# A change to a kernel

A Trainium2 kernel in Tile. Each change is traced through the code before it is run; then its result is given, and at the end why.

## The inputs

From the reference program:

~~~python
kernel_name = 'mk_seq_postln_d1_jaxref_r4_9e87a6'
_drawn_inputs = setup_inputs
def setup_inputs(seed: int=0):
    np.random.seed(seed)
    _w = jnp.asarray
    def _L0_attn_setup():
        import jax, jax.numpy as jnp
        import numpy as np
        B, T, C = (64, 64, 256)
        N_HEAD, HEAD_SIZE, KV_RANK = (16, 64, 128)
        BLOCK_SIZE = 64
        key = jax.random.key(seed)
        ks = jax.random.split(key, 5)
        HD = N_HEAD * HEAD_SIZE
        def init(k, shape):
            fan_in = shape[0]
            bound = 1.0 / np.sqrt(fan_in)
            return jax.random.uniform(k, shape, jnp.float32, -bound, bound)
        return {'x': jax.random.normal(ks[0], (B, T, C), jnp.float32), 'w_kv_down': init(ks[1], (C, KV_RANK)), 'w_kv_up': init(ks[2], (KV_RANK, 2 * HD)), 'w_q': init(ks[3], (C, HD)), 'w_out': init(ks[4], (HD, C))}
    _L0_attn_in = _L0_attn_setup()
    def _L0_ffn_setup():
        import jax, jax.numpy as jnp
        import numpy as np
        DIM = 256
        NUM_EXPERTS = 8
        HIDDEN = 1024
        CAP_FACTOR = 2.0
        B, S = (4, 512)
        key = jax.random.key(seed)
        ks = jax.random.split(key, 6)
        scale_r = 1.0 / np.sqrt(DIM)
        scale_1 = 1.0 / np.sqrt(DIM)
        scale_2 = 1.0 / np.sqrt(HIDDEN)
        return {'x': jax.random.normal(ks[0], (B, S, DIM), dtype=jnp.float32), 'router_w': jax.random.uniform(ks[1], (NUM_EXPERTS, DIM), jnp.float32, -scale_r, scale_r), 'w1': jax.random.uniform(ks[2], (NUM_EXPERTS, DIM, HIDDEN), jnp.float32, -scale_1, scale_1), 'b1': jax.random.uniform(ks[3], (NUM_EXPERTS, HIDDEN), jnp.float32, -scale_1, scale_1), 'w2': jax.random.uniform(ks[4], (NUM_EXPERTS, HIDDEN, DIM), jnp.float32, -scale_2, scale_2), 'b2': jax.random.uniform(ks[5], (NUM_EXPERTS, DIM), jnp.float32, -scale_2, scale_2)}
    _L0_ffn_in = _L0_ffn_setup()
    _d = {'L0_attn_x': _L0_attn_in['x'], 'L0_attn_w_kv_down': _L0_attn_in['w_kv_down'], 'L0_attn_w_kv_up': _L0_attn_in['w_kv_up'], 'L0_attn_w_q': _L0_attn_in['w_q'], 'L0_attn_w_out': _L0_attn_in['w_out'], 'L0_ffn_router_w': _L0_ffn_in['router_w'], 'L0_ffn_w1': _L0_ffn_in['w1'], 'L0_ffn_b1': _L0_ffn_in['b1'], 'L0_ffn_w2': _L0_ffn_in['w2'], 'L0_ffn_b2': _L0_ffn_in['b2']}
    _x0 = _d['L0_attn_x']
    _d['L0_attn_x'] = jax.random.normal(jax.random.fold_in(jax.random.key(seed), 1), (8, 1024, 256), dtype=_x0.dtype)
    del _x0
    return _d
def setup_inputs(seed=0):
    import zlib
    import numpy as np
    out = dict(_drawn_inputs(seed))
    spreads = {}
    factors = {'L0_attn_w_kv_down': 3.317,
     'L0_attn_w_kv_up': 3.225,
     'L0_attn_w_q': 8.0,
     'L0_attn_w_out': 3.342,
     'L0_ffn_b1': 8.0,
     'L0_ffn_b2': 8.0}
    for name, (base, spread) in spreads.items():
        noise = np.random.default_rng([zlib.crc32(name.encode()), seed]).standard_normal(out[name].shape)
        drawn = base * np.exp(spread * noise) if base else spread * noise
        out[name] = jnp.asarray(drawn.astype(out[name].dtype))
    for name, factor in factors.items():
        out[name] = (out[name] * factor).astype(out[name].dtype)
    return out
~~~

## The kernel

This version passes the check below.

~~~python
import math
import numpy as np
import concourse.bacc as bacc
import concourse.bass as bass
import concourse.tile as tile
from concourse import mybir
from concourse.bass import ts
from concourse.bass_isa import ReduceOp
from concourse.bass_utils import run_bass_kernel_spmd
from concourse.masks import make_identity
from concourse._compat import with_exitstack
F32 = mybir.dt.float32
F32R = mybir.dt.float32r
F16 = mybir.dt.float16
BF16 = mybir.dt.bfloat16
I32 = mybir.dt.int32
AF = mybir.ActivationFunctionType
ALU = mybir.AluOpType
AX = mybir.AxisListType
PSUM = bass.MemoryType.PSUM
DRAM = bass.MemoryType.DRAM
P = 128
EPS = 1e-5
TCKW = {}
EB = 5
EB1 = 3
DLY = 7
HI_DVE = ()
HI_POOL = ()
AB = 4
FQ = -4
KAT = (11, 12)
QAT = (13, 14)
TOK_AT = 2
BB = 4
P16B = (2, 2)
PTB = (2, 3)
ORDER = (0, 4, 1, 5, 2, 6, 3, 7)
class Split:
    def __init__(self, hi, lo):
        self.hi, self.lo = hi, lo
    def __getitem__(self, key):
        return Split(self.hi[key], self.lo[key])
def mm3(nc, out, w, x, first=True, last=True):
    nc.tensor.matmul(out, lhsT=w.hi, rhs=x.hi, start=first, stop=False)
    nc.tensor.matmul(out, lhsT=w.hi, rhs=x.lo, start=False, stop=False)
    nc.tensor.matmul(out, lhsT=w.lo, rhs=x.hi, start=False, stop=last)
@with_exitstack
def attention_phase(ctx, tc, x, w_down, w_up, w_q, w_out, router_w, x1_d, acc_d, cst):
    nc = tc.nc
    NB, T, C = x.shape
    R = w_down.shape[1]
    HD = w_q.shape[1]
    D = 64
    NPAIR = HD // P
    NQ = T // P
    NCK = C // P
    NG = NQ // 2
    E = router_w.shape[0]
    LN_P = 15 * math.log(2.0)
    wp = ctx.enter_context(tc.tile_pool(name="wp", bufs=1))
    sb = ctx.enter_context(tc.tile_pool(name="sb", bufs=2))
    sm = ctx.enter_context(tc.tile_pool(name="sm", bufs=2))
    ps_s = ctx.enter_context(tc.tile_pool(name="ps_s", bufs=2, space=PSUM))
    ps_y = ctx.enter_context(tc.tile_pool(name="ps_y", bufs=1, space=PSUM))
    ps_m = ctx.enter_context(tc.tile_pool(name="ps_m", bufs=2, space=PSUM))
    ident = cst["ident"]
    mask = wp.tile([P, T], BF16, tag="mask", name="mask")
    nc.gpsimd.memset(mask, 0.0)
    nc.gpsimd.affine_select(
        mask[:, T - P :], mask[:, T - P :], pattern=[[-1, P]], compare_op=ALU.is_ge, fill=1e30, base=0, channel_multiplier=1
    )
    wmax = wp.tile([P, 1], F32, tag="wmax", name="wmax")
    def split_weight(name, src, rows, cols, step):
        hi = wp.tile([P, rows, cols], F32R, tag=name + "h", name=name + "h")
        lo = wp.tile([P, rows, cols], F32R, tag=name + "l", name=name + "l")
        for r in range(rows):
            for c in range(0, cols, step):
                t = sb.tile([P, step], F32, tag="e", name=f"{name}_{r}_{c}", bufs=EB)
                nc.sync.dma_start(t, src[ts(r, P), c : c + step])
                nc.vector.tensor_copy(hi[:, r, c : c + step], t)
                nc.vector.tensor_tensor(lo[:, r, c : c + step], t, hi[:, r, c : c + step].bitcast(F32), ALU.subtract)
        return Split(hi, lo)
    wd = split_weight("wd", w_down, NCK, R, R)
    dram = ctx.enter_context(tc.tile_pool(name="wdram", bufs=1, space=DRAM))
    NGR = NPAIR // 2
    wqk_d = [dram.tile([P, 2, 3, P], F32R, tag=f"wqk{p}", name=f"wqk_d{p}") for p in range(NPAIR)]
    wo_d = [dram.tile([P, 2, C], F32R, tag=f"wo{p}", name=f"wo_d{p}") for p in range(NPAIR)]
    wv_d = [dram.tile([P, 2, 256], F32R, tag=f"wv{g}", name=f"wv_d{g}") for g in range(NGR)]
    wmaxs = wp.tile([P, NGR], F32, tag="wmaxs", name="wmaxs")
    def store_split(dst, srcs, name, mx=None):
        n = sum(w for _, w in srcs)
        t = sb.tile([P, n], F32, tag="e", name="ws" + name, bufs=EB)
        o = 0
        for src, w in srcs:
            nc.sync.dma_start(t[:, o : o + w], src)
            o += w
        hl = sb.tile([P, 2, n], F32R, tag="A", name="wh" + name, bufs=AB)
        nc.scalar.copy(hl[:, 0, :], t)
        nc.vector.tensor_tensor(hl[:, 1, :], t, hl[:, 0, :].bitcast(F32), ALU.subtract)
        if mx is not None:
            nc.vector.tensor_reduce(mx, t, AX.X, ALU.max, apply_absolute_value=True)
        nc.gpsimd.dma_start(dst.rearrange("p s n -> p (s n)").bitcast(F32), hl.rearrange("p s n -> p (s n)").bitcast(F32))
    for p in range(NPAIR):
        srcs = [(w_q[ts(c, P), ts(p, P)], P) for c in range(NCK)] + [(w_up[:, ts(p, P)], P)]
        store_split(wqk_d[p].rearrange("p s k n -> p s (k n)"), srcs, f"qk{p}")
        store_split(wo_d[p], [(w_out[ts(p, P), :], C)], f"o{p}")
        if p % 2 == 0:
            g = p // 2
            store_split(wv_d[g], [(w_up[:, HD + g * 256 : HD + (g + 1) * 256], 256)], f"v{g}", wmaxs[:, g : g + 1])
    def fetch(d, tag, shape, name):
        t = sb.tile(shape, F32R, tag=tag, name=name)
        r = "p s k n -> p (s k n)" if len(shape) == 4 else "p s n -> p (s n)"
        nc.scalar.dma_start(t.rearrange(r).bitcast(F32), d.rearrange(r).bitcast(F32))
        return Split(t[:, 0], t[:, 1])
    def fetch_qk(b, p, st):
        st["wqk", p] = fetch(wqk_d[p], "wqk", [P, 2, 3, P], f"wqk{b}_{p}")
    def fetch_o(b, p, st):
        st["wo", p] = fetch(wo_d[p], "wo", [P, 2, C], f"wo{b}_{p}")
    def fetch_v(b, g, st):
        st["wv", g] = fetch(wv_d[g], "wv", [P, 2, 256], f"wv{b}_{g}")
    rwT = wp.tile([P, NCK, E], F32, tag="rwT", name="rwT")
    rw_sb = sb.tile([E, C], F32, tag="e", name="rw_sb", bufs=EB)
    nc.sync.dma_start(rw_sb, router_w)
    for c in range(NCK):
        pt = ps_m.tile([P, 512], F32, tag="m", name=f"rwt{c}")
        nc.tensor.transpose(pt[:, :E], rw_sb[:, ts(c, P)], ident[:E, :E])
        nc.vector.tensor_copy(rwT[:, c, :], pt[:, :E])
    nc.vector.tensor_reduce(wmax, wmaxs, AX.X, ALU.max)
    wmax_all = wp.tile([P, 1], F32, tag="wmax_all", name="wmax_all")
    nc.gpsimd.partition_all_reduce(wmax_all, wmax, channels=P, reduce_op=ReduceOp.max)
    def load_x(b, st):
        st["xT"] = Split(
            sb.tile([P, NCK, T], F32R, tag="xTh", name=f"xTh{b}", bufs=1),
            sb.tile([P, NCK, T], F32R, tag="xTl", name=f"xTl{b}", bufs=1),
        )
        st["lat"] = Split(
            sb.tile([P, T], F32R, tag="lath", name=f"lath{b}", bufs=1),
            sb.tile([P, T], F32R, tag="latl", name=f"latl{b}", bufs=1),
        )
    def unit_x(b, st, n):
        xt = sb.tile([P, 4, C], F32, tag="e", name=f"xt{b}_{n}", bufs=EB)
        nc.scalar.dma_start(xt, x[b, ts(n, 512), :].rearrange("(t p) c -> p t c", p=P))
        for c in range(NCK):
            pt = ps_m.tile([P, 512], F32, tag="m", name=f"xp{b}_{n}_{c}")
            for j in range(4):
                nc.tensor.transpose(pt[:, ts(j, P)], xt[:, j, ts(c, P)], ident)
            hi = st["xT"].hi[:, c, ts(n, 512)]
            nc.scalar.copy(hi, pt)
            nc.vector.tensor_tensor(st["xT"].lo[:, c, ts(n, 512)], pt, hi.bitcast(F32), ALU.subtract)
    def unit_lat(b, st, n):
        pl = ps_m.tile([P, 512], F32, tag="m", name=f"pl{b}_{n}")
        for c in range(NCK):
            mm3(nc, pl, wd[:, c, :], st["xT"][:, c, ts(n, 512)], c == 0, c == NCK - 1)
        hi = st["lat"].hi[:, ts(n, 512)]
        nc.scalar.copy(hi, pl)
        nc.vector.tensor_tensor(st["lat"].lo[:, ts(n, 512)], pl, hi.bitcast(F32), ALU.subtract)
    def scales(b, st):
        lm = sm.tile([P, 1], F32, tag="lm", name=f"lm{b}")
        nc.vector.tensor_reduce(lm, st["lat"].hi.bitcast(F32), AX.X, ALU.max, apply_absolute_value=True)
        lma = sm.tile([P, 1], F32, tag="lma", name=f"lma{b}")
        nc.gpsimd.partition_all_reduce(lma, lm, channels=P, reduce_op=ReduceOp.max)
        bound = sm.tile([P, 1], F32, tag="bound", name=f"bound{b}")
        nc.vector.tensor_scalar(bound, lma, wmax_all, float(R), ALU.mult, ALU.mult)
        nc.vector.tensor_scalar(bound, bound, 2.0**-90, 2.0**90, ALU.max, ALU.min)
        nc.vector.tensor_single_scalar(bound.bitcast(I32), bound.bitcast(I32), 0x7F800000, ALU.bitwise_and)
        vs = sm.tile([P, 1], F32, tag="vs", name=f"vs{b}")
        nc.vector.tensor_scalar(vs.bitcast(I32), bound.bitcast(I32), -1.0, float((254 + 14) << 23), ALU.mult, ALU.add)
        ys = sm.tile([P, 1], F32, tag="ys", name=f"ys{b}")
        nc.vector.tensor_scalar(ys.bitcast(I32), vs.bitcast(I32), -1.0, float(254 << 23), ALU.mult, ALU.add)
        st["vs"], st["ys"] = vs, ys
    def unit_v(b, g, st, t):
        if t == 0:
            st["v", g] = sb.tile([P, NQ, 4, P], F16, tag="v", name=f"v{b}_{g}")
        v = st["v", g]
        pv = ps_m.tile([P, 2, 256], F32, tag="m", name=f"pv{b}_{g}_{t}")
        for j in range(2):
            mm3(nc, pv[:, j, :], st["lat"][:, ts(t + j, P)], st["wv", g])
        src = pv.rearrange("p b (h d) -> p (b h) d", h=4)
        hi = v[:, t : t + 2, :, 0:D].rearrange("p b h d -> p (b h) d")
        lo = v[:, t : t + 2, :, D:P].rearrange("p b h d -> p (b h) d")
        nc.scalar.activation(hi, src, AF.Copy, scale=st["vs"])
        nc.vector.scalar_tensor_tensor(lo, src, st["vs"], hi, ALU.mult, ALU.subtract)
    def own(h):
        return slice(h * D, h * D + D)
    def other(h):
        return slice(D - h * D, 2 * D - h * D)
    def unit_q(b, p, st, n):
        if n == 0:
            st["A", p] = [sb.tile([P, T], F32R, tag="A", name=f"A{b}_{p}_{h}", bufs=AB) for h in range(2)]
        A = st["A", p]
        s = ts(n, 512)
        pq = ps_m.tile([P, 512], F32, tag="m", name=f"pq{b}_{p}_{n}")
        for c in range(NCK):
            mm3(nc, pq, st["wqk", p][:, c, :], st["xT"][:, c, s], c == 0, c == NCK - 1)
        for h in range(2):
            nc.scalar.activation(A[h][own(h), s], pq[own(h), :], AF.Copy, scale=-0.125)
            nc.vector.scalar_tensor_tensor(
                A[h][other(h), s], pq[own(h), :], -0.125, A[h][own(h), s].bitcast(F32), ALU.mult, ALU.subtract
            )
    def unit_k(b, p, st, n):
        if n == 0:
            st["B", p] = [sb.tile([P, T], F32R, tag="B", name=f"B{b}_{p}_{h}", bufs=BB) for h in range(2)]
            st["kl", p] = sb.tile([P, T], F32R, tag="kl", name=f"kl{b}_{p}")
        B, kl = st["B", p], st["kl", p]
        s = ts(n, 512)
        pk = ps_m.tile([P, 512], F32, tag="m", name=f"pk{b}_{p}_{n}")
        mm3(nc, pk, st["wqk", p][:, 2, :], st["lat"][:, s])
        for h in range(2):
            nc.scalar.copy(B[h][own(h), s], pk[own(h), :])
            nc.vector.tensor_tensor(kl[own(h), s], pk[own(h), :], B[h][own(h), s].bitcast(F32), ALU.subtract)
            nc.scalar.dma_start(B[h][other(h), s].bitcast(F32), B[h][own(h), s].bitcast(F32))
    def probs(tag, i, name, bufs):
        big = i >= NQ // 2
        t = sb.tile([P, 4 * P * (NQ if big else NQ // 2)], F16, tag=f"{tag}{big}", name=f"{tag}{name}_{i}", bufs=bufs[big])
        return t[:, : 4 * P * (i + 1)].rearrange("p (h k s c) -> p h k s c", h=2, s=2, c=P)
    def scores(b, p, h, i, st):
        A, B, kl = st["A", p][h], st["B", p][h], st["kl", p]
        big = i >= NQ // 2
        if h == 0:
            st["p16", i] = probs("p16", i, f"{b}_{p}", P16B)
            if i == ORDER[0]:
                st["rs", p] = sm.tile([P, NQ, 2], F32, tag="rs", name=f"rs{b}_{p}")
        p16 = st["p16", i]
        nk = (i + 1) * P
        u = f"{b}_{p}_{h}_{i}"
        S = ps_s.tile([P, T if big else 512], F32, tag="S2" if big else "S1", name=f"S{u}", bufs=2 if big else 1)
        cs = [slice(c, min(c + 512, nk)) for c in range(0, nk, 512)]
        for c in cs:
            nc.tensor.matmul(S[:, c], lhsT=A[:, ts(i, P)], rhs=B[:, c], start=True, stop=False)
        for c in cs:
            nc.tensor.matmul(S[:, c], lhsT=A[own(h), ts(i, P)], rhs=kl[own(h), c], start=False, stop=True)
        m = sm.tile([P, 2], F32, tag="stat", name=f"stat{u}", bufs=6)
        rs = st["rs", p][:, ORDER.index(i), h : h + 1]
        e = sb.tile([P, T if big else 512], F32, tag="e" if big else "e1", name=f"e{u}", bufs=EB if big else EB1)
        nc.vector.tensor_tensor_reduce(
            out=e[:, :nk], in0=S[:, :nk], in1=mask[:, T - nk :], scale=1.0, scalar=3e38, op0=ALU.add, op1=ALU.min, accum_out=m[:, 0:1]
        )
        nc.vector.tensor_scalar(m[:, 1:2], m[:, 0:1], LN_P, None, ALU.add)
        nc.scalar.activation(e[:, :nk], e[:, :nk], AF.Exp, bias=m[:, 1:2], scale=-1.0, accum_out=rs)
        hi, lo = p16[:, h, :, 0, :], p16[:, h, :, 1, :]
        eb = e[:, :nk].rearrange("p (k c) -> p k c", c=P)
        if (i, h) in HI_POOL:
            nc.gpsimd.tensor_scalar(hi, eb, 1.0, 1.0, ALU.mult, ALU.mult)
        elif (i, h) in HI_DVE:
            nc.vector.tensor_copy(hi, eb)
        else:
            nc.scalar.copy(hi, eb)
        nc.gpsimd.tensor_tensor(lo, eb, hi, ALU.subtract)
        if h == 1:
            pT = probs("pT", i, f"{b}_{p}", PTB)
            st["pT", i] = pT
            nc.sync.dma_start_transpose(pT.rearrange("p h k s q -> p (h k s) q"), p16.rearrange("p h k s c -> p (h k s c)"))
    def values(b, p, i, st):
        v = st["v", p // 2]
        pT = st["pT", i]
        n = ORDER.index(i) % 4
        if n == 0:
            st["py"] = ps_y.tile([P, 512], F32, tag="y", name=f"py{b}_{p}_{i}")
        py = st["py"][:, ts(n, P)]
        for kb in range(i + 1):
            for s, d in ((0, 0), (0, D), (1, 0)):
                for h in range(2):
                    nc.tensor.matmul(
                        py[own(h), :],
                        lhsT=v[:, kb, (p % 2) * 2 + h, d : d + D],
                        rhs=pT[:, h, kb, s, :],
                        start=kb == 0 and (s, d) == (0, 0),
                        stop=kb == i and s == 1,
                    )
    def unit_r(b, p, st, f):
        r = sm.tile([P, NQ], F32, tag="r", name=f"r{b}_{p}_{f}")
        nc.vector.reciprocal(r, st["rs", p][:, ts(f, 4), :].rearrange("p s h -> p (s h)"))
        rb = sb.tile([P, 512], F32, tag="rb", name=f"rb{b}_{p}_{f}", bufs=1)
        rb3 = rb.rearrange("p (n d) -> p n d", d=D)
        nc.gpsimd.tensor_scalar(rb3, r.unsqueeze(2).to_broadcast([P, NQ, D]), 1.0, 1.0, ALU.mult, ALU.mult)
        pr = ps_m.tile([P, 512], F32, tag="m", name=f"pr{b}_{p}_{f}")
        for j in range(4):
            nc.tensor.transpose(pr[:, ts(j, P)], rb[:, ts(j, P)], ident)
        R = sb.tile([P, 512], F32, tag="R", name=f"R{b}_{p}_{f}", bufs=1)
        nc.scalar.copy(R, pr)
        st["R", f] = R
    def unit_y(b, p, st, f):
        y = sb.tile([P, 512], F32, tag="Y", name=f"Y{b}_{p}_{f}", bufs=1)
        nc.vector.tensor_tensor(y, st["py"], st["R", f], ALU.mult)
        s = Split(
            sb.tile([P, 512], F32R, tag="yh", name=f"yh{b}_{p}_{f}"),
            sb.tile([P, 512], F32R, tag="yl", name=f"yl{b}_{p}_{f}"),
        )
        nc.gpsimd.tensor_scalar(s.hi, y, 1.0, 1.0, ALU.mult, ALU.mult)
        nc.gpsimd.tensor_tensor(s.lo, y, s.hi.bitcast(F32), ALU.subtract)
        st["y", f] = s
    def unit_out(b, p, st, f, t):
        if p == 0 and f == 0 and t == 0:
            st["acc"] = sb.tile([P, NQ, C], F32, tag="acc", name=f"acc{b}", bufs=1)
            nc.scalar.dma_start(st["acc"], x[b].rearrange("(t p) c -> p t c", p=P))
        y = st["y", f]
        po = ps_m.tile([P, 2, C], F32, tag="m", name=f"po{b}_{p}_{f}_{t}")
        for j in range(2):
            mm3(nc, po[:, j, :], y[:, ts(t + j, P)], st["wo", p])
        i0, i1 = ORDER[f * 4 + t : f * 4 + t + 2]
        acc = st["acc"][:, i0 : i1 + 1 : i1 - i0, :]
        nc.vector.scalar_tensor_tensor(acc, po, st["ys"], acc, ALU.mult, ALU.add)
    def finish(b, st):
        acc = st["acc"]
        layer_norm(nc, sm, acc, f"a{b}")
        nc.sync.dma_start(x1_d[b][1:, 0:C].rearrange("(t p) c -> p t c", p=P), acc)
        nc.scalar.dma_start(acc_d[b][1:, :].rearrange("(t p) c -> p t c", p=P), acc)
        x1T = [sb.tile([P, T], F32, tag="e", name=f"x1T{b}_{c}", bufs=EB) for c in range(NCK)]
        for c in range(NCK):
            for n in range(T // 512):
                pt = ps_m.tile([P, 512], F32, tag="m", name=f"x1p{b}_{c}_{n}")
                for j in range(4):
                    nc.tensor.transpose(pt[:, ts(j, P)], acc[:, 4 * n + j, ts(c, P)], ident)
                nc.scalar.copy(x1T[c][:, ts(n, 512)], pt)
        pl = ps_m.tile([P, NQ, E], F32, tag="m", name=f"logit{b}")
        for t in range(NQ):
            for c in range(NCK):
                nc.tensor.matmul(pl[:, t, :], lhsT=x1T[c][:, ts(t, P)], rhs=rwT[:, c, :], start=c == 0, stop=c == NCK - 1)
        mx = sm.tile([P, NQ], F32, tag="rmx", name=f"rmx{b}")
        nc.vector.tensor_reduce(mx, pl, AX.X, ALU.max)
        g = sm.tile([P, NQ, E], F32, tag="rg", name=f"rg{b}")
        nc.vector.tensor_tensor(g, pl, mx.unsqueeze(2).to_broadcast([P, NQ, E]), ALU.subtract)
        nc.scalar.activation(g, g, AF.Exp)
        nc.vector.tensor_reduce(mx, g, AX.X, ALU.add)
        nc.vector.reciprocal(mx, mx)
        G = cst["G"][:, :, ts(b, E)]
        nc.vector.tensor_tensor(G, g, mx.unsqueeze(2).to_broadcast([P, NQ, E]), ALU.mult)
        nc.sync.dma_start(x1_d[b][1:, C : C + E].rearrange("(t p) c -> p t c", p=P), G)
    states = [dict() for _ in range(NB)]
    todo = {}
    def at(step, f, *a):
        todo.setdefault(step, []).append((f, a))
    NS = 2 * NQ
    for b in range(NB):
        st = states[b]
        base = (b * NPAIR) * NS
        pre = lambda k: -100 + k if b == 0 else base - NS + k
        at(pre(-1), load_x, b, st)
        for n in range(T // 512):
            at(pre(2 * n), unit_x, b, st, n)
            at(pre(4 + n), unit_lat, b, st, n)
        at(pre(7), scales, b, st)
        for p in range(NPAIR):
            s0 = base + p * NS
            pre = lambda k: -90 + k if s0 == 0 else s0 - NS + k
            at(pre(FQ), fetch_qk, b, p, st)
            for n in range(T // 512):
                at(pre(KAT[n]), unit_k, b, p, st, n)
                at(pre(QAT[n]), unit_q, b, p, st, n)
            if p % 2 == 0:
                at(pre(8), fetch_v, b, p // 2, st)
                for t in range(0, NQ, 2):
                    at(s0 + 1 + t // 2, unit_v, b, p // 2, st, t)
            at(s0 + NS - 6, fetch_o, b, p, st)
            for f in range(2):
                s1 = s0 + f * 8 + 8
                at(s1, unit_r, b, p, st, f)
                at(s1 + DLY, unit_y, b, p, st, f)
                for t in range(0, 4, 2):
                    at(s1 + DLY + 1 + t // 2, unit_out, b, p, st, f, t)
        at(base + NPAIR * NS + DLY + 6, finish, b, st)
    total = NB * NPAIR * NS
    for s in range(min(todo), max(todo) + 1):
        if 0 <= s < total:
            b, r = divmod(s, NPAIR * NS)
            p, r = divmod(r, NS)
            scores(b, p, r % 2, ORDER[r // 2], states[b])
        d = s - DLY
        if 0 <= d < total and d % 2 == 1:
            b, r = divmod(d, NPAIR * NS)
            p, r = divmod(r, NS)
            values(b, p, ORDER[r // 2], states[b])
        for f, a in todo.get(s, []):
            f(*a)
def layer_norm(nc, sm, x, name):
    n = x.shape[1]
    mv = sm.tile([P, n, 2], F32, tag="lnmv", name="lnmv" + name)
    for t in range(n):
        st = sm.tile([P, 6], F32, tag="lnst", name=f"lnst{name}_{t}")
        nc.vector.bn_stats(st, x[:, t, :])
        nc.vector.bn_aggr(mv[:, t, :], st)
    v = sm.tile([P, n], F32, tag="lnv", name="lnv" + name)
    nc.vector.tensor_scalar(v, mv[:, :, 1], EPS, None, ALU.add)
    r = sm.tile([P, n], F32, tag="lnr", name="lnr" + name)
    nc.vector.tensor_single_scalar(r.bitcast(I32), v.bitcast(I32), 1, ALU.logical_shift_right)
    nc.vector.tensor_scalar(r.bitcast(I32), r.bitcast(I32), -1.0, float(0x5F3759DF), ALU.mult, ALU.add)
    t = sm.tile([P, n], F32, tag="lnt", name="lnt" + name)
    for _ in range(4):
        nc.vector.tensor_tensor(t, r, r, ALU.mult)
        nc.vector.tensor_tensor(t, t, v, ALU.mult)
        nc.vector.tensor_scalar(t, t, -0.5, 1.5, ALU.mult, ALU.add)
        nc.vector.tensor_tensor(r, r, t, ALU.mult)
    for k in range(n):
        nc.vector.tensor_scalar(x[:, k, :], x[:, k, :], mv[:, k, 0:1], r[:, k : k + 1], ALU.subtract, ALU.mult)
@with_exitstack
def route_phase(ctx, tc, cst, NB, E, capacity):
    nc = tc.nc
    G, pos, X = cst["G"], cst["pos"], cst["X"]
    NQ = G.shape[1]
    BE = NB * E
    wk = ctx.enter_context(tc.tile_pool(name="wk", bufs=1))
    ps = ctx.enter_context(tc.tile_pool(name="ps_r", bufs=1, space=PSUM))
    ones = wk.tile([P, P], F16, tag="ones", name="ones")
    nc.gpsimd.memset(ones, 1.0)
    tri = wk.tile([P, P], F16, tag="tri", name="tri")
    nc.gpsimd.memset(tri, 1.0)
    nc.gpsimd.affine_select(tri, tri, pattern=[[1, P]], compare_op=ALU.is_gt, fill=0.0, base=0, channel_multiplier=-1)
    row = wk.tile([P, NQ], F32, tag="row", name="row")
    nc.gpsimd.iota(row, pattern=[[P, NQ]], base=1, channel_multiplier=1, allow_small_or_imprecise_dtypes=True)
    def over(a, n):
        return a.unsqueeze(1).to_broadcast([P, NQ, n])
    def count(ge, n, name):
        c = ps.tile([P, n], F32, tag="cnt" + name, name="cnt" + name)
        for t in range(NQ):
            nc.tensor.matmul(c, lhsT=ones, rhs=ge[:, t, :], start=t == 0, stop=t == NQ - 1)
        return c
    HALF = BE // 2
    halves = [slice(k * HALF, (k + 1) * HALF) for k in range(2)]
    thr = wk.tile([P, BE], F32, tag="thr", name="thr")
    nc.vector.memset(thr, 0.0)
    cand = wk.tile([P, BE], F32, tag="cand", name="cand")
    ok = wk.tile([P, BE], I32, tag="ok", name="ok")
    ge = wk.tile([P, NQ, BE], F16, tag="ge", name="ge")
    for bit in range(29, -1, -1):
        for k, s in enumerate(halves):
            nc.vector.tensor_single_scalar(cand[:, s].bitcast(I32), thr[:, s].bitcast(I32), 1 << bit, ALU.bitwise_or)
            nc.vector.tensor_tensor(ge[:, :, s], G[:, :, s], over(cand[:, s], HALF), ALU.is_ge)
            c = count(ge[:, :, s], HALF, str(k))
            nc.vector.tensor_single_scalar(ok[:, s], c, float(capacity), ALU.is_ge)
            nc.vector.copy_predicated(thr[:, s], ok[:, s], cand[:, s])
    def prefix(z, name):
        r = ps.tile([P, NQ, BE], F32, tag="pre", name=name, bufs=2)
        nc.tensor.matmul(r, lhsT=tri, rhs=z[:, 1:, :], start=True, stop=False)
        for j in range(2, NQ):
            nc.tensor.matmul(r[:, j:, :], lhsT=ones, rhs=z[:, 1 : NQ + 1 - j, :], start=False, stop=False)
        nc.tensor.matmul(r, lhsT=ones, rhs=z[:, :NQ, :], start=False, stop=True)
        return r
    gt, eq = ge, wk.tile([P, NQ + 1, BE], F16, tag="eq", name="eq")
    nc.vector.memset(eq[:, 0, :], 0.0)
    nc.vector.tensor_tensor(gt, G, over(thr, BE), ALU.is_gt)
    c = count(gt, BE, "g")
    need = wk.tile([P, BE], F32, tag="need", name="need")
    nc.vector.tensor_scalar(need, c, -1.0, float(capacity), ALU.mult, ALU.add)
    nc.vector.tensor_tensor(eq[:, 1:, :], G, over(thr, BE), ALU.is_equal)
    rank = prefix(eq, "rank")
    few = wk.tile([P, NQ, BE], F16, tag="few", name="few")
    nc.vector.tensor_tensor(few, rank, over(need, BE), ALU.is_lt)
    nc.vector.tensor_tensor(few, few, eq[:, 1:, :], ALU.mult)
    sel = wk.tile([P, NQ + 1, BE], F16, tag="sel", name="sel")
    nc.vector.memset(sel[:, 0, :], 0.0)
    nc.vector.tensor_tensor(sel[:, 1:, :], few, gt, ALU.add)
    slot = prefix(sel, "slot")
    far = float(64 * P)
    q = wk.tile([P, NQ, BE], F32, tag="q", name="q")
    nc.vector.scalar_tensor_tensor(q, sel[:, 1:, :], -far, slot, ALU.mult, ALU.add)
    nc.vector.tensor_scalar(q, q, far, None, ALU.add)
    rowb = row.unsqueeze(2).to_broadcast([P, NQ, BE])
    g1 = wk.tile([P, NQ, BE], F32, tag="g1", name="g1")
    g2 = wk.tile([P, NQ, BE], F32, tag="g2", name="g2")
    nc.vector.tensor_scalar(g1, q, float(P), None, ALU.is_ge)
    nc.vector.tensor_scalar(g2, q, float(2 * P), None, ALU.is_ge)
    nc.vector.scalar_tensor_tensor(q, g1, -float(P), q, ALU.mult, ALU.add)
    nc.vector.scalar_tensor_tensor(pos, g2, -float(P), q, ALU.mult, ALU.add)
    nc.vector.tensor_tensor(X[:, :, :, 2], g2, rowb, ALU.mult)
    nc.vector.tensor_tensor(g2, g1, g2, ALU.subtract)
    nc.vector.tensor_tensor(X[:, :, :, 1], g2, rowb, ALU.mult)
    nc.vector.tensor_scalar(g1, g1, -1.0, 1.0, ALU.mult, ALU.add)
    nc.vector.tensor_tensor(X[:, :, :, 0], g1, rowb, ALU.mult)
@with_exitstack
def expert_phase(ctx, tc, w1, b1, w2, b2, x1_d, acc_d, out, cst, capacity):
    nc = tc.nc
    NB, T, C = out.shape
    E, _, H = w1.shape
    NQ, NCK, NK = T // P, C // P, H // P
    ROW = C + E
    GROUPS = [(o, min(P, capacity + 1 - o)) for o in range(0, capacity + 1, P)]
    N = capacity + 1
    ident = cst["ident"]
    wk = ctx.enter_context(tc.tile_pool(name="fw", bufs=2))
    fs = ctx.enter_context(tc.tile_pool(name="fs", bufs=2))
    sm = ctx.enter_context(tc.tile_pool(name="fsm", bufs=2))
    ps = ctx.enter_context(tc.tile_pool(name="ps_f", bufs=2, space=PSUM))
    iota = wk.tile([P, P], F16, tag="iota", name="iota", bufs=1)
    nc.gpsimd.iota(iota, pattern=[[1, P]], base=0, channel_multiplier=0, allow_small_or_imprecise_dtypes=True)
    def columns(src, n, name):
        rows = src.shape[0] * n
        t = wk.tile([rows, P], F32, tag=name + "r", name=name + "r", bufs=1)
        nc.sync.dma_start(t, src.rearrange("e (k p) -> (e k) p", p=P))
        pt = ps.tile([P, 512], F32, tag="y", name=name + "p", bufs=1)
        nc.tensor.transpose(pt[:, :rows], t, ident[:rows, :rows])
        c = wk.tile([P, rows], F32, tag=name, name=name, bufs=1)
        nc.vector.tensor_copy(c, pt[:, :rows])
        return c
    b1c, b2c = columns(b1, NK, "b1"), columns(b2, NCK, "b2")
    def weights(e):
        w1s = Split(*(wk.tile([P, NCK, H], F32R, tag="w1" + s, name=f"w1{s}{e}") for s in "hl"))
        w2s = Split(*(wk.tile([P, NK, C], F32R, tag="w2" + s, name=f"w2{s}{e}") for s in "hl"))
        steps = []
        def step(w, src, s):
            t = wk.tile([P, 1024], F32, tag="ws", name=f"ws{e}_{len(steps)}")
            hi, lo = w.hi.rearrange("p a b -> p (a b)")[:, s], w.lo.rearrange("p a b -> p (a b)")[:, s]
            nc.sync.dma_start(t if src.shape[0] == P else t.rearrange("p (k c) -> p k c", c=C), src if src.shape[0] == P else src.rearrange("(k p) c -> p k c", p=P))
            nc.scalar.copy(hi, t)
            nc.vector.tensor_tensor(lo, t, hi.bitcast(F32), ALU.subtract)
        for c in range(NCK):
            steps.append((step, (w1s, w1[e, ts(c, P), :], ts(c, H))))
        n = 1024 // C
        for k in range(0, NK, n):
            steps.append((step, (w2s, w2[e, k * P : (k + n) * P, :], slice(k * C, (k + n) * C))))
        return w1s, w2s, steps
    def indices(e, b, st):
        oh = fs.tile([P, NQ, P], F16, tag="oh", name=f"oh{e}_{b}")
        k = b * E + e
        pi = ps.tile([P, len(GROUPS)], F32, tag="i", name=f"pi{e}_{b}", bufs=1)
        for t in range(NQ):
            nc.vector.tensor_scalar(oh[:, t, :], iota, cst["pos"][:, t, k : k + 1], None, ALU.is_equal)
        for t in range(NQ):
            nc.tensor.matmul(pi, lhsT=oh[:, t, :], rhs=cst["X"][:, t, k, :], start=t == 0, stop=t == NQ - 1)
        idx = sm.tile([P, len(GROUPS)], I32, tag="idx", name=f"idx{e}_{b}", bufs=TOK_AT + 6)
        nc.vector.tensor_copy(idx, pi)
        st["idx"] = idx
    def gather(e, b, st):
        tok = fs.tile([P, len(GROUPS), ROW], F32, tag="tok", name=f"tok{e}_{b}", bufs=TOK_AT + 2)
        for g, (o, n) in enumerate(GROUPS):
            nc.gpsimd.indirect_dma_start(
                out=tok[:n, g, :],
                out_offset=None,
                in_=x1_d[b],
                in_offset=bass.IndirectOffsetOnAxis(ap=st["idx"][:n, g : g + 1], axis=0),
            )
        st["tok"] = tok
    def tokens(e, b, st):
        tok = st["tok"]
        tT = Split(*(fs.tile([P, NCK, N], F32R, tag="tT" + s, name=f"tT{s}{e}_{b}") for s in "hl"))
        for c in range(NCK):
            pt = ps.tile([P, N], F32, tag="t", name=f"pt{e}_{b}_{c}", bufs=1)
            for g, (o, n) in enumerate(GROUPS):
                nc.tensor.transpose(pt[:, o : o + n], tok[:n, g, ts(c, P)], ident[:n, :n])
            nc.scalar.copy(tT.hi[:, c, :], pt)
            nc.vector.tensor_tensor(tT.lo[:, c, :], pt, tT.hi[:, c, :].bitcast(F32), ALU.subtract)
        st["tT"] = tT
    def hidden(e, b, st, w1s):
        h = Split(*(fs.tile([P, NK, N], F32R, tag="h" + s, name=f"h{s}{e}_{b}") for s in "hl"))
        for k in range(NK):
            ph = ps.tile([P, N], F32, tag="h", name=f"ph{e}_{b}_{k}", bufs=2)
            for c in range(NCK):
                mm3(nc, ph, w1s[:, c, ts(k, P)], st["tT"][:, c, :], c == 0, c == NCK - 1)
            a = fs.tile([P, N], F32, tag="g", name=f"g{e}_{b}_{k}", bufs=3)
            nc.scalar.activation(a, ph, AF.Gelu, bias=b1c[:, e * NK + k : e * NK + k + 1], scale=1.0)
            nc.vector.tensor_copy(h.hi[:, k, :], a)
            nc.vector.tensor_tensor(h.lo[:, k, :], a, h.hi[:, k, :].bitcast(F32), ALU.subtract)
        st["h"] = h
    def outputs(e, b, st, w2s):
        h, tok, idx = st["h"], st["tok"], st["idx"]
        oT = fs.tile([P, NCK, N], F32, tag="oT", name=f"oT{e}_{b}")
        for c in range(NCK):
            po = ps.tile([P, N], F32, tag="o", name=f"po{e}_{b}_{c}", bufs=2)
            for k in range(NK):
                mm3(nc, po, w2s[:, k, ts(c, P)], h[:, k, :], k == 0, k == NK - 1)
            nc.scalar.activation(oT[:, c, :], po, AF.Identity, bias=b2c[:, e * NCK + c : e * NCK + c + 1], scale=1.0)
        yo = fs.tile([P, len(GROUPS), C], F32, tag="yo", name=f"yo{e}_{b}", bufs=4)
        for g, (o, n) in enumerate(GROUPS):
            py = ps.tile([P, 512], F32, tag="y", name=f"py{e}_{b}_{g}", bufs=1)
            for c in range(NCK):
                nc.tensor.transpose(py[:n, ts(c, P)], oT[:, c, o : o + n], ident)
            nc.vector.tensor_scalar(yo[:n, g, :], py[:n, :C], tok[:n, g, C + e : C + e + 1], None, ALU.mult)
        st["yo"] = yo
    def scatter(e, b, st, g):
        n = GROUPS[g][1]
        nc.gpsimd.indirect_dma_start(
            out=acc_d[b],
            out_offset=bass.IndirectOffsetOnAxis(ap=st["idx"][:n, g : g + 1], axis=0),
            in_=st["yo"][:n, g, :],
            in_offset=None,
            compute_op=ALU.add,
        )
    def finish(b):
        a = fs.tile([P, NQ, C], F32, tag="fin", name=f"fin{b}")
        nc.sync.dma_start(a, acc_d[b][1:, :].rearrange("(t p) c -> p t c", p=P))
        layer_norm(nc, sm, a, f"f{b}")
        nc.sync.dma_start(out[b].rearrange("(t p) c -> p t c", p=P), a)
    units = [(e, b) for e in range(E) for b in range(NB)]
    states = [dict() for _ in units]
    ws = {0: weights(0)}
    for f, a in ws[0][2]:
        f(*a)
    NGR = len(GROUPS)
    for k in range(len(units) + TOK_AT + 2 + NGR):
        if k < len(units):
            indices(*units[k], states[k])
            gather(*units[k], states[k])
        u = k - TOK_AT
        if 0 <= u < len(units):
            tokens(*units[u], states[u])
        u -= 1
        if 0 <= u < len(units):
            e, b = units[u]
            hidden(e, b, states[u], ws[e][0])
            if e + 1 < E:
                if b == 0:
                    ws[e + 1] = weights(e + 1)
                steps = ws[e + 1][2]
                n = len(steps)
                for f, a in steps[b * n // NB : (b + 1) * n // NB]:
                    f(*a)
        u -= 1
        if 0 <= u < len(units):
            e, b = units[u]
            outputs(e, b, states[u], ws[e][1])
        for g in range(NGR - 1, -1, -1):
            if 0 <= u - g < len(units):
                e, b = units[u - g]
                scatter(e, b, states[u - g], g)
                if e == E - 1 and g == NGR - 1:
                    finish(b)
@with_exitstack
def body(ctx, tc, x, w_down, w_up, w_q, w_out, router_w, w1, b1, w2, b2, out):
    nc = tc.nc
    NB, T, C = x.shape
    E = router_w.shape[0]
    capacity = T * 2 // E + 1
    cp = ctx.enter_context(tc.tile_pool(name="cst", bufs=1))
    dram = ctx.enter_context(tc.tile_pool(name="rows", bufs=1, space=DRAM))
    x1_d = [dram.tile([T + 1, C + E], F32, tag=f"x1{b}", name=f"x1_d{b}") for b in range(NB)]
    acc_d = [dram.tile([T + 1, C], F32, tag=f"acc{b}", name=f"acc_d{b}") for b in range(NB)]
    cst = {"ident": cp.tile([P, P], F32, tag="ident", name="ident")}
    make_identity(nc, cst["ident"])
    cst["G"] = cp.tile([P, T // P, NB * E], F32, tag="G", name="G")
    with tc.tile_pool(name="zero", bufs=1) as zp:
        zero = zp.tile([1, C + E], F32, tag="zero", name="zero")
        nc.vector.memset(zero, 0.0)
        for b in range(NB):
            nc.sync.dma_start(x1_d[b][0:1, :], zero)
            nc.scalar.dma_start(acc_d[b][0:1, :], zero[:, :C])
    attention_phase(tc, x, w_down, w_up, w_q, w_out, router_w, x1_d, acc_d, cst)
    with tc.tile_pool(name="slots", bufs=1) as sp:
        cst["pos"] = sp.tile([P, T // P, NB * E], F32, tag="pos", name="pos")
        cst["X"] = sp.tile([P, T // P, NB * E, 3], F16, tag="X", name="X")
        route_phase(tc, cst, NB, E, capacity)
        expert_phase(tc, w1, b1, w2, b2, x1_d, acc_d, out, cst, capacity)
_INS = [
    "L0_attn_x",
    "L0_attn_w_kv_down",
    "L0_attn_w_kv_up",
    "L0_attn_w_q",
    "L0_attn_w_out",
    "L0_ffn_router_w",
    "L0_ffn_w1",
    "L0_ffn_b1",
    "L0_ffn_w2",
    "L0_ffn_b2",
]
def kernel(**inputs):
    nc = bacc.Bacc("TRN2", target_bir_lowering=False, num_devices=1)
    arrays, args = {}, []
    for name in _INS:
        a = np.ascontiguousarray(inputs[name])
        arrays[f"in_{name}_dram"] = a
        args.append(nc.dram_tensor(f"in_{name}_dram", a.shape, mybir.dt.from_np(a.dtype), kind="ExternalInput").ap())
    args.append(nc.dram_tensor("out_0_dram", inputs[_INS[0]].shape, F32, kind="ExternalOutput").ap())
    with tile.TileContext(nc, **TCKW) as tc:
        body(tc, *args)
    r = run_bass_kernel_spmd(nc, [arrays], core_ids=[0])
    return r.results[0]["out_0_dram"]
~~~

## The check

Each version is built for the chip and then run in the instruction-level simulator with its race detector on. The run must end, and the outputs must be finite and agree with the reference within bounds. A version can fail by a data race, a semaphore race, a deadlock, NaN or inf, wrong values, a read of memory that it has not written, or a refusal by the build. The simulator fills memory that was never written with NaN and refuses most reads of bytes that still belong to an earlier tile. Tile gives a tile its slot at its first write; tiles of one tag take their slots in the order in which the code first writes them, while other ready work may be reordered; a deadlock over slots is found when the kernel is built.

## Change 1, to the kernel above

~~~diff
--- before.py
+++ after.py
@@ -29,8 +29,8 @@
 HI_POOL = ()
 AB = 4
 FQ = -4
-KAT = (11, 12)
-QAT = (13, 14)
+KAT = (1, 3)
+QAT = (5, 7)
 TOK_AT = 2
 BB = 4
 P16B = (2, 2)
~~~

### Trace

1. The diff has two hunk lines. `KAT` goes from (11, 12) to (1, 3): the steps at which `unit_k` runs move. It touches tags "B", "kl", PSUM tag "m", and reads "wqk" and `st["lat"]`. `QAT` goes from (13, 14) to (5, 7): the steps of `unit_q` move. It touches tag "A", PSUM "m", and reads "wqk" and `st["xT"]`. No shape, dtype or pool size changes.

2. Constants. x is (8, 1024, 256), so NB = 8, T = 1024, NQ = 8, NS = 16. HD = 1024 gives NPAIR = 8, and a batch spans 128 steps. `T // 512` = 2, so n is 0 or 1.

3. First trip, b = 0, p = 0. The batch block uses `-100 + k`: `load_x` at -101, `unit_x` at -100 and -98, `unit_lat` at -96 and -95, `scales` at -93. The pair block uses `-90 + k`: `fetch_qk` at -94, `unit_k` at -89 and -87, `unit_q` at -85 and -83. Every input is written before its reader in code order, and `scores` begins at step 0. This trip is sound.

4. Middle trip, b = 0, p = 3, s0 = 48. `fetch_qk` at 28, `unit_k` at 33 and 35, `unit_q` at 37 and 39, first `scores` at 48. Does the earlier `unit_k` collide on tag "B"? There are 4 slots and 2 tiles per pair. The first write of pair 3 at step 33 takes the slots of pair 1, whose scores span 16 to 31. They are already issued at step 33, so the slots can be released by instructions earlier in the code. Tag "kl" has 2 slots and follows the same count.

5. Tag "A", 4 slots, shared with the setup tiles `wh...`. Pair 3 first writes at step 37 and takes pair 1's slots, last read at step 31. Setup tiles are all stored before the loop. Tag "wqk", 2 slots: pair 3's fetch at 28 replaces pair 1, whose `unit_q` now ends at 16 - 16 + 7 = 7. That lifetime is shorter than before, so nothing blocks here.

6. Next batch, b = 1, p = 0: base = 128, s0 = 128. `pre` in the batch block is now `base - NS + k` = 112 + k. `load_x` at 111; `unit_x` at 112 and 114; `unit_lat` at 116 and 117; `scales` at 119. In the pair block `s0 == 0` is false, so `pre(k)` = 112 + k too: `fetch_qk` at 108, `unit_k` at 113 and 115, `unit_q` at 117 and 119.

7. Does `unit_q` find xT? It reads `st["xT"][:, c, s]` at 117 for n = 0 and 119 for n = 1; `unit_x` wrote those halves at 112 and 114. Both are written earlier in the trace.

8. Does `unit_k` find lat? At step 113 it issues `mm3(nc, pk, st["wqk", p][:, 2, :], st["lat"][:, s])`. The key `st["lat"]` exists, since `load_x` made the tiles at 111, so Python raises nothing. The only writers are `nc.scalar.copy(hi, pl)` and the subtract into `st["lat"].lo` in `unit_lat`, at 116 and 117. Columns 0..511 are read at 113 and columns 512..1023 at 115, both before any write of `lath1` or `latl1`. The old offsets put these reads at 123 and 124, after 117.

9. Can the dependency tracking turn the order round? It follows program order: a read traced before a write gets no edge from that write, and the later write becomes a write after read. Nothing makes the matmul wait for the latent projection of batch 1.

10. What bytes would be there? "lath" and "latl" have bufs=1, and the slot belonged to `lath0` and `latl0`. A slot goes to a tile at its first write, so at step 113 the new tile has had none. The read meets a tile with no written contents, over bytes last owned by batch 0. That is a refused read, ahead of any value comparison. Had it been let through, K of pair 0 would be built from batch 0's latents.

11. Remaining trips: pairs 1 to 7 of batch 1 run `unit_k` from step 129 on, after 117, so they are sound. The fault repeats for p = 0 in each batch 1 to 7. The last, b = 7, has base 896: `unit_k` at 881 and 883, `unit_lat` at 884 and 885.

12. Weighing: slot pressure on B, kl, A and wqk closes. The read of batch 1's latent tile before its first write is fixed in the code order and is present on every schedule, so it comes first. A deadlock in slot assignment or wrong values are weaker alternatives. The forecast is a failure by a read of unwritten memory.

Verdict before the run: it reads memory that it has not written, or goes out of bounds (chance of passing: 2 in 100).

### Result

The version read memory that it had not written, or went out of bounds.

~~~text
RuntimeError: Attempt to read data for sbuf tensor lath1_4160 (id: 558) accessed memory that's potentially conflicting with
  - lath0_315 (line 138, id: 61)
~~~

## Trying a fix

Steps 8 and 10 found this fault: `lath1_4160` is the tile read too early, and `lath0_315` (line 138) the earlier owner of its bytes. `unit_k` must follow `unit_lat` for each half; moving only `KAT` does that and leaves `QAT`, which is sound, early.

~~~diff
--- before.py
+++ after.py
@@ -30,5 +30,5 @@
 AB = 4
 FQ = -4
-KAT = (1, 3)
+KAT = (5, 6)
 QAT = (5, 7)
 TOK_AT = 2
~~~

For batch 1, `unit_lat` runs at 116 and 117 and `unit_k` now at 117 and 118, so each half is written before it is read; later batches repeat this. Pair 7 of batch 0 reads its latents at 101 and 102, before the slot changes owner. Tags "B" and "kl" still reuse slots whose scores are already issued, and no space total changes. The remaining risk is a schedule-dependent race among the moved DMAs, which seems small. Chance of passing: 91 in 100.

The patched version passed the check.

The run shows that changing `KAT` alone is enough: the patched version passed with `QAT = (5, 7)` kept; it was not run on a chip. The patch cures the fault. It gives up part of the advance: `unit_k` moves six steps earlier than with `KAT = (11, 12)`, instead of ten and nine. Moving the batch block's `unit_lat` earlier, with `load_x` and `unit_x` still ahead of it, is another place to mend, untested.

## Why change 1 failed

The deciding rule comes from the code and the check: a reader traced before its writer gets no wait on it, and most reads of bytes that still belong to an earlier tile are refused, this matmul's among them. In the passing kernel `KAT = (11, 12)` gave 123 and 124, after the writes at 116 and 117.

A chip would be harmed: K of pair 0 in batches 1 to 7 would come from latents that are not that batch's, by the code's order; not run.

The trace in hindsight. The forecast was right. Step 8 decided it, and step 10 named the earlier owner, which the message confirms. The result settles step 12's doubt: the refused read was the failure, not a slot deadlock or a value comparison. The slot closures on "B", "kl", "A" and "wqk" rest on printed counts; the patched version, with `QAT` unchanged and `KAT` at 5 and 6, is consistent with them.

To carry over. When schedule offsets of a software-pipelined unit move earlier, compute its absolute step for the first pair of a later batch, where two offset schemes share one base, and compare it with the step that writes each tile it reads. The prologue (here -89 against -96 and -95) can hide the inversion.
